# Layernorm, GELU-gated cross-attention to a context, layernorm, four-layer ternary-weight feed-forward

A Trainium2 kernel in Tile, and a series of changes to it. Each change is traced through the code, then its result is given.

The kernel handles 2,048 rows as `NT` = 4 tiles of 512. For each tile `phase_a` normalises two batches, transposes them on TensorE, applies the gated context product and leaves the residual in `x1` and the transposed second norm in `xT`; `ffn` then runs the gated layer, two GELU layers and the output projection, and stores 128-row blocks of `out`. In the first block the weights are copied to F32R and every activation that enters `ffn` or is made in it is split into `hi` and `lo`, both of which enter the same PSUM accumulation, while `pump` interleaves the next tile's `phase_a` with the matmuls of the current one. A count of weights altered by the F32R copy is reduced to `flag`, and a block under `tc.If` can recompute all of `out` with plain F32 operands. Ordering comes from the tile framework: slots per tag, with semaphores derived from each tile's writers and readers.

## The reference

~~~python
import numpy as np
import jax
import jax.numpy as jnp
def _softmax(x, axis=-1):
    return jax.nn.softmax(x, axis=axis)
def _gelu(x):
    return jax.nn.gelu(x, approximate=True)
def _silu(x):
    return jax.nn.silu(x)
def _sigmoid(x):
    return jax.nn.sigmoid(x)
def _layernorm(x, axis=-1, eps=1e-05):
    m = jnp.mean(x, axis=axis, keepdims=True)
    v = jnp.var(x, axis=axis, keepdims=True)
    return (x - m) / jnp.sqrt(v + eps)
def _scatter_add(tgt, idx, src, axis=0):
    return tgt.at[idx].add(src)
def _segment_sum(src, seg, n):
    return jax.ops.segment_sum(src, seg, n)
kernel_name = 'mk_xattn_ffn_d1_seqx_r4_f8169c'
def setup_inputs(seed: int=0):
    np.random.seed(seed)
    _w = jnp.asarray
    def _rec_inputs():
        import jax
        import jax.numpy as jnp
        _rk = jax.random.key(seed)
        x = -0.000125 + 0.9999 * jax.random.normal(jax.random.fold_in(_rk, 1), (8, 256, 256), jnp.float32)
        _lenS = 256 - jax.random.randint(jax.random.fold_in(_rk, 7), (8,), 0, max(1, 256 // 4) + 1, jnp.int32)
        _lenS2 = 120 - jax.random.randint(jax.random.fold_in(_rk, 8), (8,), 0, max(1, 120 // 4) + 1, jnp.int32)
        _ctx_1024P = jax.random.normal(jax.random.fold_in(_rk, 11), (8, 16, 256), jnp.float32)
        _ctx_1024c = jax.random.dirichlet(jax.random.fold_in(_rk, 511), 0.3 * jnp.ones((16,), jnp.float32), (8, 120))
        _ctx_1024t = jnp.einsum('bsk,bkd->bsd', _ctx_1024c, _ctx_1024P)
        _ctx_1024t = _ctx_1024t * jax.lax.rsqrt(jnp.mean(jnp.square(_ctx_1024t)) + 1e-12) * 0.953939
        ctx_1024 = -1.78809e-06 + 0.0312453 * (_ctx_1024t + 0.3 * jax.random.normal(jax.random.fold_in(_rk, 611), (8, 120, 256), jnp.float32))
        return (x, ctx_1024)
    x, ctx_1024 = _rec_inputs()
    def _L0_xattn_setup():
        import jax, jax.numpy as jnp
        import numpy as np
        E, T, H, F = (16, 512, 256, 1024)
        key = jax.random.key(seed)
        kx, k1, k2, k3 = jax.random.split(key, 4)
        s = 1.0 / np.sqrt(H)
        return {'x': jax.random.normal(kx, (E, T, H), dtype=jnp.float32), 'w1': jax.random.normal(k1, (E, F, H), dtype=jnp.float32) * s, 'v1': jax.random.normal(k2, (E, F, H), dtype=jnp.float32) * s, 'w2': jax.random.normal(k3, (E, F, H), dtype=jnp.float32) * s}
    _L0_xattn_all = _L0_xattn_setup()
    _L0_xattn_in = {k: v for k, v in _L0_xattn_all.items() if k in ()}
    del _L0_xattn_all
    def _L0_ffn_setup():
        import jax, jax.numpy as jnp
        import numpy as np
        D_IN, D_HID = (256, 1024)
        def _ternary(key, shape):
            return jax.random.randint(key, shape, -1, 2).astype(jnp.float32)
        def _tlin(x, w, s):
            return jnp.einsum('bsi,oi->bso', x, w) * s
        key = jax.random.key(seed)
        ks = jax.random.split(key, 12)
        inv = lambda fan: 1.0 / np.sqrt(fan).astype(np.float32)
        return {'x': jax.random.normal(ks[0], (4, 512, D_IN), dtype=jnp.float32), 'w1_w': _ternary(ks[1], (D_HID, D_IN)), 'w1_s': jax.random.uniform(ks[2], (D_HID,), dtype=jnp.float32) * inv(D_IN), 'w2_w': _ternary(ks[3], (D_HID, D_IN)), 'w2_s': jax.random.uniform(ks[4], (D_HID,), dtype=jnp.float32) * inv(D_IN), 'h1_w': _ternary(ks[5], (D_HID, D_HID)), 'h1_s': jax.random.uniform(ks[6], (D_HID,), dtype=jnp.float32) * inv(D_HID), 'h2_w': _ternary(ks[7], (D_HID, D_HID)), 'h2_s': jax.random.uniform(ks[8], (D_HID,), dtype=jnp.float32) * inv(D_HID), 'w3_w': _ternary(ks[9], (D_IN, D_HID)), 'w3_s': jax.random.uniform(ks[10], (D_IN,), dtype=jnp.float32) * inv(D_HID)}
    _L0_ffn_all = _L0_ffn_setup()
    _L0_ffn_in = {k: v for k, v in _L0_ffn_all.items() if k in ('w1_w', 'w1_s', 'w2_w', 'w2_s', 'h1_w', 'h1_s', 'h2_w', 'h2_s', 'w3_w', 'w3_s')}
    del _L0_ffn_all
    return {'x': x, 'ctx_1024': ctx_1024, 'L0_ffn_w1_w': _L0_ffn_in['w1_w'], 'L0_ffn_w1_s': _L0_ffn_in['w1_s'], 'L0_ffn_w2_w': _L0_ffn_in['w2_w'], 'L0_ffn_w2_s': _L0_ffn_in['w2_s'], 'L0_ffn_h1_w': _L0_ffn_in['h1_w'], 'L0_ffn_h1_s': _L0_ffn_in['h1_s'], 'L0_ffn_h2_w': _L0_ffn_in['h2_w'], 'L0_ffn_h2_s': _L0_ffn_in['h2_s'], 'L0_ffn_w3_w': _L0_ffn_in['w3_w'], 'L0_ffn_w3_s': _L0_ffn_in['w3_s']}
def reference(x, ctx_1024, L0_ffn_w1_w, L0_ffn_w1_s, L0_ffn_w2_w, L0_ffn_w2_s, L0_ffn_h1_w, L0_ffn_h1_s, L0_ffn_h2_w, L0_ffn_h2_s, L0_ffn_w3_w, L0_ffn_w3_s):
    import jax
    import jax.numpy as jnp
    def _L0_xattn_ref(x, w1, v1, w2):
        import jax, jax.numpy as jnp
        import numpy as np
        E, T, H, F = (16, 512, 256, 1024)
        x1 = jnp.einsum('eth,efh->etf', x, w1)
        x2 = jnp.einsum('eth,efh->etf', x, v1)
        h = jax.nn.gelu(x1, approximate=True) * x2
        return jnp.einsum('etf,efh->eth', h, w2)
    def _L0_ffn_ref(x, w1_w, w1_s, w2_w, w2_s, h1_w, h1_s, h2_w, h2_s, w3_w, w3_s):
        import jax, jax.numpy as jnp
        import numpy as np
        D_IN, D_HID = (256, 1024)
        def _ternary(key, shape):
            return jax.random.randint(key, shape, -1, 2).astype(jnp.float32)
        def _tlin(x, w, s):
            return jnp.einsum('bsi,oi->bso', x, w) * s
        h = jax.nn.silu(_tlin(x, w1_w, w1_s)) * _tlin(x, w2_w, w2_s)
        h = jax.nn.gelu(_tlin(h, h1_w, h1_s), approximate=False)
        h = jax.nn.gelu(_tlin(h, h2_w, h2_s), approximate=False)
        return _tlin(h, w3_w, w3_s)
    x = x + _L0_xattn_ref(_layernorm(x, axis=-1), ctx_1024, ctx_1024, ctx_1024)
    x = x + _L0_ffn_ref(_layernorm(x, axis=-1), L0_ffn_w1_w, L0_ffn_w1_s, L0_ffn_w2_w, L0_ffn_w2_s, L0_ffn_h1_w, L0_ffn_h1_s, L0_ffn_h2_w, L0_ffn_h2_s, L0_ffn_w3_w, L0_ffn_w3_s)
    return x
_drawn_inputs = setup_inputs
def setup_inputs(seed=0):
    import zlib
    import numpy as np
    out = dict(_drawn_inputs(seed))
    spreads = {}
    factors = {}
    for name, (base, spread) in spreads.items():
        noise = np.random.default_rng([zlib.crc32(name.encode()), seed]).standard_normal(out[name].shape)
        drawn = base * np.exp(spread * noise) if base else spread * noise
        out[name] = jnp.asarray(drawn.astype(out[name].dtype))
    for name, factor in factors.items():
        out[name] = (out[name] * factor).astype(out[name].dtype)
    return out
~~~

## The kernel

This version passes the check below.

~~~python
from contextlib import ExitStack
import concourse.bass as bass
import concourse.tile as tile
from concourse import mybir
from concourse._compat import with_exitstack
from concourse.masks import make_identity
F32 = mybir.dt.float32
F32R = mybir.dt.float32r
BF16 = mybir.dt.bfloat16
I32 = mybir.dt.int32
AF = mybir.ActivationFunctionType
ALU = mybir.AluOpType
AX = mybir.AxisListType
PSUM = bass.MemoryType.PSUM
P = 128
NB = 8
S = 256
D = 256
L = 120
F = 1024
TT = 512
EPS = 1e-5
GELU_C = 0.044715
GELU_S = 0.7978845608028654
NCH = 22
FORCE_GENERAL = True
@with_exitstack
def xattn_ffn_kernel(ctx: ExitStack, tc: tile.TileContext, x, ctxT, ctxN, wall, scal, s3, out):
    nc = tc.nc
    NT = NB * S // TT
    const = ctx.enter_context(tc.tile_pool(name="const", bufs=1))
    ident = const.tile([P, P], F32, name="ident")
    make_identity(nc, ident)
    eps_exp = const.tile([P, 2], F32, name="eps_exp")
    nc.vector.memset(eps_exp, -0.5)
    ones = const.tile([P, 1], F32, name="ones")
    nc.vector.memset(ones, 1.0)
    sc = const.tile([P, 32], F32, name="sc")
    sc_half = const.tile([P, 8], F32, name="sc_half")
    sc_glu = const.tile([P, 8], F32, name="sc_glu")
    s3b = const.tile([P, D], F32, name="s3b")
    cnt = const.tile([P, NCH], F32, name="cnt")
    def layernorm(pool, src, dst):
        st = pool.tile([P, 2, 6], F32, name="ln_st")
        mv = pool.tile([P, 2, 2], F32, name="ln_mv")
        ve = pool.tile([P, 2], F32, name="ln_ve")
        rs = pool.tile([P, 2], F32, name="ln_rs")
        for j in range(2):
            nc.vector.bn_stats(st[:, j, :], src[:, j, :])
            nc.vector.bn_aggr(mv[:, j, :], st[:, j, :])
        nc.vector.tensor_scalar_add(ve, mv[:, :, 1], EPS)
        nc.gpsimd.tensor_tensor(rs, ve, eps_exp, op=ALU.pow)
        for j in range(2):
            nc.vector.tensor_scalar(
                dst[:, j, :], src[:, j, :], mv[:, j, 0:1], rs[:, j : j + 1],
                op0=ALU.subtract, op1=ALU.mult,
            )
    def transpose_blocks(ps, src):
        for k in range(2):
            for j in range(2):
                nc.tensor.transpose(
                    ps[:, k, j * P : (j + 1) * P], src[:, j, k * P : (k + 1) * P], ident
                )
    def ffn(split, wr, xT, x1, t, acts, work, pmm, pout, pump=lambda step: None):
        parts = range(2 if split else 1)
        DT = F32R if split else F32
        def w12(side, k, m):
            return wr[m // 2][:, (((m % 2) * 2 + side) * 2 + k) * P :][:, :P]
        def wh(layer, k, m):
            return wr[4 + 8 * layer + m][:, k * P : (k + 1) * P]
        def split_act(m, write_full, write_hi=None):
            hi = acts.tile([P, TT], DT, tag=f"hi{m}", name=f"hi{m}")
            if not split:
                write_full(hi)
                return [hi]
            lo = acts.tile([P, TT], DT, tag=f"lo{m}", name=f"lo{m}")
            full = work.tile([P, TT], F32, tag="full", name="full", bufs=3)
            write_full(full)
            if write_hi is None:
                nc.scalar.copy(hi, full)
            else:
                write_hi(hi)
            nc.vector.tensor_sub(lo, full, hi.bitcast(F32))
            return [hi, lo]
        h = []
        for m in range(8):
            ps = []
            for side in range(2):
                p = pmm.tile([P, TT], F32, tag="mm", name="mm")
                n = 0
                for k in range(2):
                    for i in parts:
                        nc.tensor.matmul(
                            p, lhsT=w12(side, k, m), rhs=xT[i][:, k, :],
                            start=(n == 0), stop=(n == 2 * len(parts) - 1),
                        )
                        n += 1
                ps.append(p)
            def glu(o):
                nc.scalar.activation(o, ps[0], AF.Tanh, scale=sc_half[:, m : m + 1])
                nc.vector.scalar_tensor_tensor(o, o, 1.0, ps[0], op0=ALU.add, op1=ALU.mult)
                nc.vector.scalar_tensor_tensor(
                    o, o, sc_glu[:, m : m + 1], ps[1], op0=ALU.mult, op1=ALU.mult)
            h.append(split_act(m, glu))
            pump(m)
        for layer in range(2):
            g = []
            for m0 in range(0, 8, 2):
                ps = [pmm.tile([P, TT], F32, tag="mm", name="mm") for _ in range(2)]
                order = [(k, mm) for mm in range(2) for k in range(7)] + [(7, 0), (7, 1)]
                for k, mm in order:
                    for i in parts:
                        nc.tensor.matmul(
                            ps[mm], lhsT=wh(layer, k, m0 + mm), rhs=h[k][i],
                            start=(k == 0 and i == 0), stop=(k == 7 and i == len(parts) - 1),
                        )
                for mm in range(2):
                    m = m0 + mm
                    col = 16 + 8 * layer + m
                    gelu = lambda o: nc.scalar.activation(o, ps[mm], AF.Gelu, scale=sc[:, col : col + 1])
                    g.append(split_act(m, gelu, gelu))
                    pump(8 + 8 * layer + m)
            h = g
        for blk in range(TT // P):
            po = pout.tile([P, D], F32, tag="po", name="po")
            n = 0
            for k in range(8):
                w3 = wr[20 + k // 4][:, (k % 4) * D : (k % 4 + 1) * D]
                for i in parts:
                    nc.tensor.matmul(
                        po, lhsT=h[k][i][:, blk * P : (blk + 1) * P], rhs=w3,
                        start=(n == 0), stop=(n == 8 * len(parts) - 1),
                    )
                    n += 1
            b = t * (TT // P) + blk
            o = work.tile([P, D], F32, tag="o", name="o")
            nc.vector.tensor_mul(o, po, s3b)
            nc.vector.tensor_add(o, o, x1[:, blk, :])
            nc.sync.dma_start(out[b * P : (b + 1) * P, :], o)
    def load_batch(b, pool):
        xb = pool.tile([P, 2, D], F32, tag="xb", name="xb")
        nc.sync.dma_start(xb, x[b * S : (b + 1) * S, :].rearrange("(j p) d -> p j d", p=P))
        cT = pool.tile([P, 2, L], F32, tag="cT", name="cT")
        nc.sync.dma_start(cT, ctxT[b])
        cN = pool.tile([L, D], F32, tag="cN", name="cN")
        nc.sync.dma_start(cN, ctxN[b])
        return xb, cT, cN
    def phase_a(loaded, x1, finish, pool, psum):
        xb, cT, cN = loaded
        xn = pool.tile([P, 2, D], F32, tag="xn", name="xn")
        layernorm(pool, xb, xn)
        yield
        ps = psum.tile([P, 2, S], F32, tag="pa", name="ps_t")
        transpose_blocks(ps, xn)
        xnT = pool.tile([P, 2, S], F32, tag="xnT", name="xnT", bufs=1)
        nc.scalar.copy(xnT, ps)
        yield
        pg = psum.tile([P, 2, S], F32, tag="pa", name="ps_g")
        g0 = pg[:L, 0, :]
        for k in range(2):
            nc.tensor.matmul(g0, lhsT=cT[:, k, :], rhs=xnT[:, k, :], start=(k == 0), stop=(k == 1))
        e = pool.tile([L, S], F32, tag="ge", name="ge", bufs=1)
        q = pool.tile([L, S], F32, tag="gq", name="gq", bufs=1)
        nc.scalar.activation(e, g0, AF.Square)
        nc.vector.tensor_scalar(e, e, GELU_C, 1.0, op0=ALU.mult, op1=ALU.add)
        nc.vector.tensor_mul(q, e, g0)
        nc.scalar.activation(q, q, AF.Tanh, scale=GELU_S)
        nc.vector.scalar_tensor_tensor(q, q, 1.0, g0, op0=ALU.add, op1=ALU.mult)
        nc.vector.scalar_tensor_tensor(e, q, 0.5, g0, op0=ALU.mult, op1=ALU.mult)
        yield
        py = psum.tile([P, 2, D], F32, tag="pa", name="ps_y")
        for j in range(2):
            nc.tensor.matmul(py[:, j, :], lhsT=e[:, j * P : (j + 1) * P], rhs=cN, start=True, stop=True)
        nc.vector.tensor_add(x1, xb, py)
        yield
        xn2 = pool.tile([P, 2, D], F32, tag="xn", name="xn2")
        layernorm(pool, x1, xn2)
        yield
        ps2 = psum.tile([P, 2, S], F32, tag="pa", name="ps_t2")
        transpose_blocks(ps2, xn2)
        finish(ps2)
        yield
    with ExitStack() as es:
        wpool = es.enter_context(tc.tile_pool(name="wpool", bufs=1))
        stage = es.enter_context(tc.tile_pool(name="stage", bufs=3))
        pa = es.enter_context(tc.tile_pool(name="pa", bufs=2))
        xtp = es.enter_context(tc.tile_pool(name="xtp", bufs=1))
        x1p = es.enter_context(tc.tile_pool(name="x1p", bufs=2))
        acts = es.enter_context(tc.tile_pool(name="acts", bufs=2))
        work = es.enter_context(tc.tile_pool(name="work", bufs=2))
        ppa = es.enter_context(tc.tile_pool(name="ppa", bufs=2, space=PSUM))
        pmm = es.enter_context(tc.tile_pool(name="pmm", bufs=4, space=PSUM))
        pout = es.enter_context(tc.tile_pool(name="pout", bufs=2, space=PSUM))
        wr = [None] * NCH
        def load_weight(c):
            w32 = stage.tile([P, 1024], F32, tag="w32", name="w32")
            nc.sync.dma_start(w32, wall[c])
            w = wpool.tile([P, 1024], F32R, tag=f"w{c}", name=f"w{c}")
            nc.scalar.copy(w, w32)
            nc.vector.scalar_tensor_tensor(
                w32, w.bitcast(F32), 1.0, w32, op0=ALU.mult, op1=ALU.not_equal,
                accum_out=cnt[:, c : c + 1],
            )
            wr[c] = w
        xTs, x1s = {}, {}
        def start_tile(t):
            x1s[t] = x1p.tile([P, TT // P, D], F32, tag="x1", name="x1")
            xTs[t] = [xtp.tile([P, 2, TT], F32R, tag=f"xT{i}", name=f"xT{i}") for i in range(2)]
            for half in range(2):
                def finish(ps2, half=half):
                    hi, lo = (y[:, :, half * S : (half + 1) * S] for y in xTs[t])
                    nc.scalar.copy(hi, ps2)
                    nc.vector.tensor_sub(lo, ps2, hi.bitcast(F32))
                yield phase_a(
                    load_batch(2 * t + half, pa), x1s[t][:, 2 * half : 2 * half + 2, :],
                    finish, pa, ppa,
                )
        first = list(start_tile(0))
        nc.sync.dma_start(sc, scal)
        nc.vector.tensor_scalar_mul(sc_half, sc[:, 0:8], 0.5)
        nc.vector.tensor_mul(sc_glu, sc_half, sc[:, 8:16])
        for c in range(4):
            load_weight(c)
        nc.sync.dma_start(s3b, s3.partition_broadcast(P))
        for g in first:
            for _ in g:
                pass
        for t in range(NT):
            gens = []
            def pump(step):
                if step == 8 and t + 1 < NT:
                    gens.extend(start_tile(t + 1))
                while gens:
                    try:
                        next(gens[0])
                        return
                    except StopIteration:
                        gens.pop(0)
            if t == 0:
                for c in range(4, NCH):
                    load_weight(c)
            ffn(True, wr, xTs[t], x1s[t], t, acts, work, pmm, pout, pump)
            while gens:
                pump(0)
        tot = const.tile([P, 1], F32, name="tot")
        nc.vector.tensor_reduce(tot, cnt, axis=AX.X, op=ALU.add)
        pf = pout.tile([P, D], F32, tag="po", name="pf")
        nc.tensor.matmul(pf[0:1, 0:1], lhsT=tot, rhs=ones, start=True, stop=True)
        flag = const.tile([1, 1], I32, name="flag")
        nc.vector.tensor_copy(flag, pf[0:1, 0:1])
    inexact = nc.values_load(flag[0:1, 0:1])
    with tc.If(inexact == 0 if FORCE_GENERAL else inexact != 0):
        with ExitStack() as es:
            wpool = es.enter_context(tc.tile_pool(name="gw", bufs=1))
            pa = es.enter_context(tc.tile_pool(name="gpa", bufs=2))
            xtp = es.enter_context(tc.tile_pool(name="gxt", bufs=1))
            acts = es.enter_context(tc.tile_pool(name="gacts", bufs=2))
            work = es.enter_context(tc.tile_pool(name="gwork", bufs=2))
            ppa = es.enter_context(tc.tile_pool(name="gppa", bufs=2, space=PSUM))
            pmm = es.enter_context(tc.tile_pool(name="gpmm", bufs=4, space=PSUM))
            pout = es.enter_context(tc.tile_pool(name="gpout", bufs=2, space=PSUM))
            wg = []
            for c in range(NCH):
                w = wpool.tile([P, 1024], F32, tag=f"g{c}", name=f"g{c}")
                nc.sync.dma_start(w, wall[c])
                wg.append(w)
            for t in range(NT):
                xT = xtp.tile([P, 2, TT], F32, tag="xT", name="xTg")
                x1 = xtp.tile([P, TT // P, D], F32, tag="x1", name="x1g")
                for half in range(2):
                    for _ in phase_a(
                        load_batch(2 * t + half, pa), x1[:, 2 * half : 2 * half + 2, :],
                        lambda ps2: nc.scalar.copy(xT[:, :, half * S : (half + 1) * S], ps2),
                        pa, ppa,
                    ):
                        pass
                ffn(False, wg, [xT], x1, t, acts, work, pmm, pout)
def kernel(**inputs):
    import numpy as np
    import concourse.bacc as bacc
    from concourse.bass_utils import run_bass_kernel_spmd
    a = {k: np.asarray(v) for k, v in inputs.items()}
    w = lambda n: a[f"L0_ffn_{n}"]
    lay = lambda y: y.reshape(y.shape[0] // P, P, -1, P).transpose(0, 3, 2, 1)
    w12 = np.stack([lay(w("w1_w")), lay(w("w2_w"))], axis=2)
    w12 = w12.reshape(4, 2, P, 512).transpose(0, 2, 1, 3).reshape(4, P, 1024)
    h1 = lay(w("h1_w")).reshape(8, P, 1024)
    h2 = lay(w("h2_w")).reshape(8, P, 1024)
    w3 = w("w3_w").T.reshape(2, 4, P, D).transpose(0, 2, 1, 3).reshape(2, P, 1024)
    wall = np.concatenate([w12, h1, h2, w3], axis=0)
    col = lambda n: w(n).reshape(8, P).T
    scal = np.concatenate([col("w1_s"), col("w2_s"), col("h1_s"), col("h2_s")], axis=1)
    c = a["ctx_1024"]
    arrays = {
        "x_d": a["x"].reshape(NB * S, D),
        "ctxT_d": c.transpose(0, 2, 1).reshape(NB, 2, P, L).transpose(0, 2, 1, 3),
        "ctxN_d": c,
        "wall_d": wall,
        "scal_d": scal,
        "s3_d": w("w3_s"),
    }
    arrays = {k: np.ascontiguousarray(v) for k, v in arrays.items()}
    nc = bacc.Bacc("TRN2", target_bir_lowering=False, num_devices=1)
    args = [
        nc.dram_tensor(k, v.shape, mybir.dt.from_np(v.dtype), kind="ExternalInput").ap()
        for k, v in arrays.items()
    ]
    o = nc.dram_tensor("out_d", (NB * S, D), F32, kind="ExternalOutput").ap()
    with tile.TileContext(nc) as tc:
        xattn_ffn_kernel(tc, *args, o)
    r = run_bass_kernel_spmd(nc, [arrays], core_ids=[0])
    return r.results[0]["out_d"].reshape(NB, S, D)
~~~

## The check

Each version is built for the chip and then run in the instruction-level simulator with its race detector on. The run must end, and the outputs must be finite and agree with the reference within bounds. A version can fail by a data race (a PSUM bank conflict among them), a semaphore race, a deadlock, NaN or inf, wrong values, a read of memory that it has not written, or a refusal by the build. The simulator fills memory that was never written with NaN and refuses most reads of bytes that still belong to an earlier tile. Tile gives a tile its slot at its first write; tiles of one tag take their slots in the order in which the code first writes them, while other ready work may be reordered; a deadlock over slots is found when the kernel is built.

## Change 1, to the kernel above

~~~diff
--- before.py
+++ after.py
@@ -23,7 +23,7 @@
 GELU_C = 0.044715
 GELU_S = 0.7978845608028654
 NCH = 22
-FORCE_GENERAL = True
+FORCE_GENERAL = False
 @with_exitstack
 def xattn_ffn_kernel(ctx: ExitStack, tc: tile.TileContext, x, ctxT, ctxN, wall, scal, s3, out):
     nc = tc.nc
@@ -74,7 +74,7 @@
                 write_full(hi)
                 return [hi]
             lo = acts.tile([P, TT], DT, tag=f"lo{m}", name=f"lo{m}")
-            full = work.tile([P, TT], F32, tag="full", name="full", bufs=3)
+            full = work.tile([P, TT], F32, tag="full", name="full")
             write_full(full)
             if write_hi is None:
                 nc.scalar.copy(hi, full)
@@ -159,8 +159,8 @@
         g0 = pg[:L, 0, :]
         for k in range(2):
             nc.tensor.matmul(g0, lhsT=cT[:, k, :], rhs=xnT[:, k, :], start=(k == 0), stop=(k == 1))
-        e = pool.tile([L, S], F32, tag="ge", name="ge", bufs=1)
-        q = pool.tile([L, S], F32, tag="gq", name="gq", bufs=1)
+        e = pool.tile([L, S], F32, tag="ge", name="ge")
+        q = pool.tile([L, S], F32, tag="gq", name="gq")
         nc.scalar.activation(e, g0, AF.Square)
         nc.vector.tensor_scalar(e, e, GELU_C, 1.0, op0=ALU.mult, op1=ALU.add)
         nc.vector.tensor_mul(q, e, g0)
~~~

The change runs the general path only when `inexact` is nonzero, gives `full` the `work` pool's two slots instead of three, and gives `ge` and `gq` two slots each instead of one. Two things are to be checked: whether the split path alone leaves correct values in every row of `out`, and whether the tiles of the first block's pools still fit in a partition of SBUF together.

The feed-forward weights come from `_ternary`, so they are -1, 0 or 1. An F32R copy keeps them, every `not_equal` yields 0, `inexact` is 0 and the guarded block is skipped. In the first block `b = t * (TT // P) + blk` runs from 0 to 15, and sixteen stores of 128 rows cover all 2,048 rows. `lo` holds `full` minus `hi`, and both multiply exact weights in one fp32 group, so the split loses only the rounding of `lo`. The third `full` waits for the first one's `tensor_sub`, which needs only earlier work.

For space, tiles are padded to multiples of 32 bytes per partition. `const` takes 1,952, `wpool` 22 x 4,096 = 90,112, `stage` 12,288, `xtp` and `x1p` 8,192 each, `acts` 65,536. `pa` now holds 8,288 bytes in each of two slots plus 2,048 for `xnT`, 18,624. `work` needs 2 x 2,048 + 2 x 1,024 = 6,144. The total is 211,040. The Trainium skill's SBUF page leaves about 208 KiB, 212,992 bytes, so the pools fit.

Verdict: it passes the check.

Result: the version passed the check.

## Change 2, to the kernel above

~~~diff
--- before.py
+++ after.py
@@ -74,7 +74,7 @@
                 write_full(hi)
                 return [hi]
             lo = acts.tile([P, TT], DT, tag=f"lo{m}", name=f"lo{m}")
-            full = work.tile([P, TT], F32, tag="full", name="full", bufs=3)
+            full = work.tile([P, TT], F32, tag="full", name="full")
             write_full(full)
             if write_hi is None:
                 nc.scalar.copy(hi, full)
~~~

The change drops `bufs=3` from the tile `full` in `split_act`, so that its tag takes the `work` pool's two slots. Two things are to be checked: whether each `full` is read by `tensor_sub`, and by `nc.scalar.copy` where that runs, before its slot is rewritten, and whether those readers can finish without waiting on the write of a later `full`.

Each tile creates 24 `full` tiles, eight in the gated loop and eight per hidden layer. In the gated loop the Tanh activation writes first, two `scalar_tensor_tensor` lines rewrite in place, then `nc.scalar.copy(hi, full)` and `nc.vector.tensor_sub(lo, full, hi.bitcast(F32))` read. In a hidden layer one activation writes it and `tensor_sub` is its only reader. With two slots, the first write of the third `full` waits for those readers of the first, so no value is overwritten unread.

Those readers need destinations in `acts`. Tags `hi{m}` and `lo{m}` have two slots, so each tile waits for the readers of the one two earlier. The second hidden layer waits for the first hidden layer's matmuls; the next tile's gated layer waits for this tile's second hidden layer; the next first hidden layer waits for this tile's `po` matmuls. Those matmuls need `mm` or `po` banks, freed by earlier evacuations. Every wait points to earlier code, so no circle forms. The general path returns from `split_act` before any `full` exists.

Verdict: it passes the check.

Result: the version passed the check.

## Change 3, to the kernel above

~~~diff
--- before.py
+++ after.py
@@ -23,7 +23,7 @@
 GELU_C = 0.044715
 GELU_S = 0.7978845608028654
 NCH = 22
-FORCE_GENERAL = True
+FORCE_GENERAL = False
 @with_exitstack
 def xattn_ffn_kernel(ctx: ExitStack, tc: tile.TileContext, x, ctxT, ctxN, wall, scal, s3, out):
     nc = tc.nc
~~~

The change sets `FORCE_GENERAL` to False, so that the block under `tc.If` runs when `inexact` is nonzero instead of when it is zero. Two things are to be checked: whether every column of `cnt` is written before the reduction so that `flag` counts the weights that F32R rounding alters, and whether the split path alone writes all of `out` within the bounds.

`load_weight` runs for `c` 0 to 3 before the first tile and for 4 to 21 at `t == 0`, and each call writes its own column through `accum_out=cnt[:, c : c + 1]`. All 22 columns are therefore written before `nc.vector.tensor_reduce(tot, cnt, axis=AX.X, op=ALU.add)`. Each call compares the F32R copy `w` with `w32`. The matmul with `ones` then adds `tot` over 128 partitions. The largest possible count, 22 x 1,024 x 128 = 2,883,584, is below 2^24 and exact in fp32. The weights are -1, 0 and 1, so nothing differs, `flag` is 0 and `inexact != 0` is false.

The split path's results then stay in `out`. Four tiles times four blocks give `b` from 0 to 15, and `out[b * P : (b + 1) * P, :]` covers all 2,048 rows. Every activation that meets an F32R weight is `hi` plus `lo`, the remainder after `hi` is subtracted, and both are accumulated with `start` only on the first matmul of the group. The weights are exact, so the error that the split leaves is the rounding of the small term `lo`. No pool changes size.

Verdict: it passes the check.

Result: the version passed the check.

## Change 4, on top of change 1

~~~diff
--- before.py
+++ after.py
@@ -23,7 +23,7 @@
 GELU_C = 0.044715
 GELU_S = 0.7978845608028654
 NCH = 22
-FORCE_GENERAL = False
+FORCE_GENERAL = True
 @with_exitstack
 def xattn_ffn_kernel(ctx: ExitStack, tc: tile.TileContext, x, ctxT, ctxN, wall, scal, s3, out):
     nc = tc.nc
@@ -74,7 +74,7 @@
                 write_full(hi)
                 return [hi]
             lo = acts.tile([P, TT], DT, tag=f"lo{m}", name=f"lo{m}")
-            full = work.tile([P, TT], F32, tag="full", name="full")
+            full = work.tile([P, TT], F32, tag="full", name="full", bufs=3)
             write_full(full)
             if write_hi is None:
                 nc.scalar.copy(hi, full)
~~~

The change sets `FORCE_GENERAL` back to True and gives `full` three slots again, while `ge` and `gq` keep the two slots of the `pa` pool. Two things are to be checked: whether the first block's pools with the larger `full` fit in a partition of SBUF beside `const`, and whether the general path, run when `inexact` is zero, writes correct values to all of `out`.

Tiles are padded to multiples of 32 bytes per partition. `const` holds 512 for `ident`, 1,024 for `s3b`, 128 for `sc`, 96 for `cnt` and six small tiles of 32, which is 1,952. `wpool` takes 90,112, `stage` 12,288, `xtp` 8,192, `x1p` 8,192 and `acts` 65,536. One slot of `pa` holds `xb` 2,048, `cT` 960, `cN` 1,024, `xn` 2,048, the four layernorm tiles 160, and `ge` and `gq` 1,024 each: 8,288. Two slots plus the single `xnT` of 2,048 make 18,624.

These sum to 204,896. The Trainium skill's SBUF page leaves about 208 KiB after the descriptor scratch, 212,992 bytes, so at most 8,096 remain for `work`. Three slots of `full` are 6,144 and two of `o` are 2,048, together 8,192. The pool is at least 96 bytes too large, and the build cannot place `work`.

The general path is not at fault: its pools open after the first `ExitStack` has closed, and its loops store all sixteen blocks. The build ends before it matters.

Verdict: the build refuses it.

Result: the version was refused by the build.

~~~text
ValueError: Not enough space for pool "work" with 8 kb per partition, max_allocated=0 in MemoryType.SB. There was 7.75 kb per partition left
  Pool allocated at kernel.py:190
  line 310, in kernel: xattn_ffn_kernel(tc, *args, o)
~~~

## Change 5, on top of change 3

~~~diff
--- before.py
+++ after.py
@@ -74,7 +74,7 @@
                 write_full(hi)
                 return [hi]
             lo = acts.tile([P, TT], DT, tag=f"lo{m}", name=f"lo{m}")
-            full = work.tile([P, TT], F32, tag="full", name="full", bufs=3)
+            full = work.tile([P, TT], F32, tag="full", name="full")
             write_full(full)
             if write_hi is None:
                 nc.scalar.copy(hi, full)
~~~

The change drops `bufs=3` from the tile `full`, leaving it the `work` pool's two slots, in the version whose general path runs only when `inexact` is nonzero. Two things are to be checked: whether both slots of `full` are freed by reads that depend on no later write of that tag, and whether `hi` and `lo` are formed from the same `full` values before its slot is reused.

Take three consecutive tiles of the tag, for `m` = 0, 1 and 2 of one layer. The first two take the two slots, and the third's first write, a ScalarE activation, waits until `nc.vector.tensor_sub(lo, full, hi.bitcast(F32))` of `m` = 0 has read its slot. That subtraction needs `hi0` and a free slot of `lo0`. Each of those tags has two slots, and the reused one belongs to the layer before last, whose readers are matmuls written earlier. Those matmuls wait for one of four `mm` banks or two `po` banks, freed by reads of earlier `ps` or `po`. No link leads to a later `full`, so both slots are always freed.

In the gated loop `hi` is copied from `full` and `lo` is `full` minus `hi`; both are readers the next writer must wait for. In the hidden layers `hi` comes from a second `gelu` over the same `ps[mm]` and scale column, and `lo` is again `full` minus that `hi`. So `hi` plus `lo` gives `full` up to the rounding of `lo`. With exact ternary weights, `inexact` is 0 and these results remain in `out`.

Verdict: it passes the check.

Result: the version passed the check.
